# A change to a kernel

A Trainium2 kernel in Tile for eight cores. Each change is traced through the code before it is run; then its result is given, and at the end why.

## The inputs

From the reference program:

~~~python
kernel_name = 'mk_flamingo_gated_d1_seqx_r4_9703c6'
~~~

The reference program's inputs, by name, type and shape, before any split over the cores:

~~~text
x: bfloat16 [8, 256, 512]
ctx_2048: bfloat16 [8, 256, 512]
g_xattn: bfloat16 [1]
g_ffn: bfloat16 [1]
L0_xattn_ssm_kernel: bfloat16 [32, 512]
L0_xattn_D: bfloat16 [32]
L0_ffn_W1: bfloat16 [6, 2048, 512]
L0_ffn_B1: bfloat16 [6, 2048]
L0_ffn_W2: bfloat16 [6, 512, 2048]
L0_ffn_B2: bfloat16 [6, 512]
L0_ffn_LN_G: bfloat16 [5, 512]
L0_ffn_LN_B: bfloat16 [5, 512]
~~~

## The kernel

This version passes the check below.

~~~python
from concourse import mybir
import concourse.bass as bass
from concourse.ap import AP
from concourse.masks import make_identity
BF = mybir.dt.bfloat16
F32 = mybir.dt.float32
I32 = mybir.dt.int32
ALU = mybir.AluOpType
ACT = mybir.ActivationFunctionType
ALLC = ("core_a", "core_b", "hbm")
GROUPS = [list(range(8))]
NB = 6
EPS = 1e-5
MAGIC = float(0x5F3759DF)
def input_shard_spec():
    return {
        "x": (None, ALLC, None),
        "ctx_2048": (None, ALLC, None),
        "L0_xattn_ssm_kernel": (ALLC, None),
        "L0_xattn_D": (ALLC,),
        "L0_ffn_W1": (None, "hbm", ("core_a", "core_b")),
        "L0_ffn_W2": (None, None, ALLC),
    }
def view(ap, dims, offset=0):
    return AP(tensor=ap.tensor, offset=ap.offset + offset, ap=[list(ap.ap[0])] + [list(d) for d in dims])
def kernel(tc, ins, outs):
    nc = tc.nc
    W1, W2 = ins["L0_ffn_W1"], ins["L0_ffn_W2"]
    ssm = ins["L0_xattn_ssm_kernel"]
    out = outs[0]
    def rsqrt_steps(pool, v, shape, tag, dt=F32):
        y = pool.tile(shape, F32, name="nw_y" + tag)
        a = pool.tile(shape, F32, name="nw_a" + tag)
        h = pool.tile(shape, F32, name="nw_h" + tag)
        p = pool.tile(shape, F32, name="nw_p" + tag)
        r = pool.tile(shape, dt, name="nw_r" + tag)
        c = 0.375 ** 0.5
        V = nc.vector
        return r, [
            lambda: V.tensor_scalar(y[:].bitcast(I32), v.bitcast(I32), -0.5, MAGIC, ALU.mult, ALU.add),
            lambda: V.tensor_tensor(a[:], y[:], y[:], ALU.mult),
            lambda: V.scalar_tensor_tensor(h[:], a[:], c, v, ALU.mult, ALU.mult),
            lambda: V.scalar_tensor_tensor(p[:], h[:], -10.0 / 3.0 * c, h[:], ALU.add, ALU.mult),
            lambda: V.scalar_tensor_tensor(r[:], p[:], 1.875, y[:], ALU.add, ALU.mult),
        ]
    PE, ACTE, DVE, SP = mybir.EngineType.PE, mybir.EngineType.Activation, mybir.EngineType.DVE, mybir.EngineType.SP
    with (
        tc.sbuf_pool(name="const", bufs=1) as cp,
        tc.sbuf_pool(name="wb", bufs=3) as wb,
        tc.sbuf_pool(name="stage", bufs=2) as sp,
        tc.sbuf_pool(name="act", bufs=2) as ap_,
        tc.sbuf_pool(name="small", bufs=1) as sm,
        tc.psum_pool(name="psa", bufs=4) as psa,
        tc.psum_pool(name="psb", bufs=3) as psb,
        tc.psum_pool(name="pss", bufs=1) as pss,
        tc.tile_pool(name="dram", bufs=1, space=bass.MemoryType.DRAM) as dp,
        tc.manual_schedule(engines={PE, ACTE, DVE, SP}),
    ):
        nc.scalar.preload_act_table(ACT.Gelu)
        xr = cp.tile([128, 2, 512], BF, name="xr")
        cr = cp.tile([128, 2, 512], BF, name="cr")
        xf = ins["x"][:, :, :].rearrange("b r l -> (b r) l")
        cf = ins["ctx_2048"][:, :, :].rearrange("b r l -> (b r) l")
        s4 = cp.tile([4, 640], BF, name="s4")
        d4 = cp.tile([4, 1], BF, name="d4")
        T = cp.tile([128, 4, 512], BF, name="T")
        s_ = ssm[:, :]
        gg = cp.tile([128, 2], BF, name="gg")
        nc.sync.dma_start(out=cr[:], in_=cf.rearrange("(t p) l -> p t l", p=128))
        nc.scalar.dma_start(out=xr[:], in_=xf.rearrange("(t p) l -> p t l", p=128))
        nc.sync.dma_start(out=s4[:, 128:640], in_=ssm[:, :])
        nc.scalar.dma_start(out=d4[:], in_=ins["L0_xattn_D"][:].rearrange("(p o) -> p o", o=1))
        nc.sync.dma_start(out=T[:, :, 128:512], in_=AP(tensor=s_.tensor, offset=s_.offset + 1, ap=[[1, 128], [512, 4], [1, 384]]))
        for i, nm in enumerate(("g_xattn", "g_ffn")):
            g_ = ins[nm][:]
            nc.scalar.dma_start(out=gg[:, i:i + 1], in_=AP(tensor=g_.tensor, offset=g_.offset, ap=[[0, 128], [1, 1]]))
        w1n, w2n = {}, {}
        def load_w1(blk):
            w1n[blk] = sp.tile([128, 8, 128], BF, name="w1n")
            nc.sync.dma_start(out=w1n[blk][:].rearrange("p q d -> p (q d)"), in_=W1[blk].rearrange("(p q) d -> p (q d)", p=128))
        def load_w2(blk):
            w2n[blk] = sp.tile([128, 4, 256], BF, name="w2n")
            nc.sync.dma_start(out=w2n[blk][:].rearrange("p q h -> p (q h)"), in_=W2[blk].rearrange("(p q) h -> p q h", p=128))
        def load_w(blk):
            load_w1(blk)
            load_w2(blk)
        load_w1(0)
        nc.vector.memset(s4[:, 0:128], 0.0)
        ident = cp.tile([128, 128], BF, name="ident")
        make_identity(nc, ident[:])
        onesm = cp.tile([128, 128], BF, name="onesm")
        nc.vector.memset(onesm[:], 1.0 / 512.0)
        junk = pss.tile([128, 2, 128], F32, name="st")
        def warm(n):
            for _ in range(n):
                nc.tensor.matmul(junk[:, 0], lhsT=onesm[:], rhs=onesm[:], start=True, stop=True)
        warm(24)
        perm = cp.tile([128, 4, 12, 4], BF, name="perm")
        idv = ident[:].rearrange("p (b h r) -> p h r b", b=4, h=4)
        for h in range(4):
            nc.vector.tensor_copy(perm[:, h, 0:8], idv[:, h])
        nc.vector.tensor_copy(perm[:, :, 8:12].rearrange("p h r b -> p h (r b)"), perm[:, :, 0:4].rearrange("p h r b -> p h (r b)"))
        w1b, w2b = {}, {}
        def gather(dst, parts):
            with tc.collective(replica_groups=GROUPS, shared_outs=[dst[:]], sems=1) as cc:
                (recv,) = cc.sems
                inc = 0
                for d, s, rep, kw in parts:
                    inc += cc.remote_dma_broadcast_einops(d, s, remote_sem=recv, repeat=rep, **kw)
                cc.wait_inc(recv, inc, acquire=[dst[:]])
        def prep(blk, which):
            if which == 1:
                t = sp.tile([128, 4, 32, 8], BF, name="w1t")
                src = t[:].rearrange("p a j q -> p a (j q)")
                def step(i):
                    nc.vector.transpose(t[:, 2 * i:2 * i + 2].rearrange("p a j q -> p q a j"),
                                        w1n[blk][:].rearrange("p q (a i) -> p q a i", a=4)[:, :, 2 * i:2 * i + 2])
            else:
                t = sp.tile([128, 4, 2, 32, 4], BF, name="w2t")
                src = t[:].rearrange("p a e j q -> p a (e j q)")
                def step(i):
                    nc.vector.transpose(t[:, :, i].rearrange("p a j q -> p q a j"),
                                        w2n[blk][:].rearrange("p q (e a i) -> p e q a i", e=2, a=4)[:, i])
            return src, step
        def send(blk, which, src):
            w = (w1b, w2b)[which - 1]
            buf = w[blk] = wb.tile([128, 8, 4, 256], BF, name="wbuf")
            gather(buf, [(buf[32 * a:32 * a + 32], src[:, a, :], "R (b i) x -> S i R b x", dict(sizes=dict(b=4))) for a in range(4)])
        def send_first(which, t):
            w = (w1b, w2b)[which - 1]
            buf = w[0] = wb.tile([128, 8, 4, 256], BF, name="wbuf")
            gather(buf, [(buf[:].rearrange("p r b x -> p r (b x)"), t, "R p f -> S p R f", {})])
        crev = cp.tile([128, 2, 512], BF, name="crev")
        for t in range(2):
            nc.vector.tensor_copy(crev[:, t], cr[:, t, ::-1])
        nc.vector.tensor_tensor(s4[:, 128:129], s4[:, 128:129], d4[:], ALU.add)
        for h in range(4):
            sv = s4[h:h + 1, :]
            nc.sync.dma_start(out=T[:, h, 0:128], in_=AP(tensor=sv.tensor, offset=sv.offset + 1, ap=[list(sv.ap[0]), [1, 128], [1, 128]]))
        cx = [cp.tile([128, 4, 4, 48], BF, name="cx%d" % t) for t in range(2)]
        qx = [cp.tile([128, 4, 4, 48], BF, name="qx%d" % t) for t in range(2)]
        def to_feature(src, dst, t, rev, dve=True):
            for l2 in range(2):
                ps = psa.tile([128, 2, 192], F32, name="pa")
                for i in range(2):
                    lb = 2 * l2 + i
                    s = (3 - lb) if rev else lb
                    nc.tensor.matmul(ps[:, i], lhsT=src[:, t, 128 * s:128 * s + 128], rhs=perm[:].rearrange("p h r b -> p (h r b)"),
                                     start=(i == 0), stop=True, skip_group_check=True)
                o = dst[t][:, 2 * l2:2 * l2 + 2].rearrange("p l h c -> p l (h c)")
                if l2 == 0 and dve:
                    nc.vector.tensor_copy(o, ps[:])
                else:
                    nc.scalar.copy(o, ps[:])
        kv = {}
        def make_kv(eng, t, mb):
            if mb == 0:
                kv[t] = ap_.tile([128, 4, 4, 160], BF, name="kv", bufs=2)
            c0 = cx[t][:, mb, :, 0:32]
            eng.tensor_tensor(
                view(kv[t][:, mb], [[160, 4], [32, 5], [1, 32]]),
                view(c0, [[48, 4], [0, 5], [1, 32]]),
                view(c0, [[48, 4], [4, 5], [1, 32]]), ALU.mult)
        load_w2(0)
        to_feature(crev, cx, 0, True)
        to_feature(crev, cx, 1, True, dve=False)
        warm(6)
        psw = psb.tile([128, 8, 128], BF, name="pb")
        for q_ in range(8):
            nc.tensor.transpose(psw[:, q_], w1n[0][:, q_], ident[:])
        w1x = sp.tile([128, 4, 32, 8], BF, name="w1t")
        nc.scalar.copy(w1x[:], psw[:].rearrange("p q (b j) -> p b j q", b=4))
        send_first(1, w1x[:].rearrange("p b j q -> p (b j q)"))
        tg = cp.tile([128, 2], F32, name="tg")
        nc.scalar.activation(tg[:], gg[:], ACT.Tanh)
        q = cp.tile([128, 2, 512], BF, name="q")
        def q_tasks(t):
            st_ = sm.tile([128, 6], F32, name="bst%d" % t)
            mv = sm.tile([128, 2], F32, name="mv%d" % t)
            ve = sm.tile([128, 1], F32, name="ve%d" % t)
            rsg = sm.tile([128, 1], F32, name="rsg%d" % t)
            r, steps = rsqrt_steps(sm, ve[:], [128, 1], "q%d" % t)
            return [
                lambda: nc.vector.bn_stats(st_[:], xr[:, t]),
                lambda: nc.vector.bn_aggr(mv[:], st_[:]),
                lambda: nc.vector.tensor_scalar(ve[:], mv[:, 1:2], EPS, None, ALU.add),
            ] + steps + [
                lambda: nc.vector.tensor_tensor(rsg[:], r[:], tg[:, 0:1], ALU.mult),
                lambda: nc.vector.tensor_scalar(q[:, t], xr[:, t], mv[:, 0:1], rsg[:], ALU.subtract, ALU.mult),
            ]
        Q = q_tasks(0)
        Q[0]()
        for mb in range(4):
            make_kv(nc.vector, 0, mb)
            Q[mb + 1]()
        for f in Q[5:]:
            f()
        Q = q_tasks(1)
        for mb in range(4):
            make_kv(nc.gpsimd, 1, mb)
        def w2_first():
            w2x = sp.tile([128, 4, 2, 32, 4], BF, name="w2t")
            psw = psb.tile([128, 2, 4, 128], BF, name="pb")
            for e in range(2):
                for q_ in range(4):
                    nc.tensor.transpose(psw[:, e, q_], w2n[0][:, q_, 128 * e:128 * e + 128], ident[:])
                nc.scalar.copy(w2x[:, :, e], psw[:, e].rearrange("p q (k j) -> p k j q", k=4))
            send_first(2, w2x[:].rearrange("p k e j q -> p (k e j q)"))
        b1n = cp.tile([96, 128], BF, name="b1n")
        nc.sync.dma_start(out=b1n[:], in_=ins["L0_ffn_B1"][:, :].rearrange("b (g c) -> (b g) c", c=128))
        pn = cp.tile([64, 128], BF, name="pn")
        nc.sync.dma_start(out=pn[0:24], in_=ins["L0_ffn_B2"][:, :].rearrange("b (k c) -> (b k) c", c=128))
        nc.sync.dma_start(out=pn[24:44], in_=ins["L0_ffn_LN_G"][:, :].rearrange("b (k c) -> (b k) c", c=128))
        nc.sync.dma_start(out=pn[44:64], in_=ins["L0_ffn_LN_B"][:, :].rearrange("b (k c) -> (b k) c", c=128))
        load_w(1)
        b2row = cp.tile([128, 512], BF, name="b2row")
        bl = ins["L0_ffn_B2"][5:6, :]
        nc.sync.dma_start(out=b2row[:], in_=AP(tensor=bl.tensor, offset=bl.offset, ap=[[0, 128], [1, 512]]))
        def ln_state(half):
            return sm.tile([128, 2, 4, 128], BF, name="zq%d" % half)
        def ln_tasks(half, zq, blk, res):
            o = {}
            def sums():
                a = sm.tile([128, 2, 2, 128], BF, name="zs%d" % half)
                nc.vector.tensor_tensor(a[:], zq[:, :, 0:2], zq[:, :, 2:4], ALU.add)
                o["s"] = sm.tile([128, 2, 128], BF, name="zt%d" % half)
                nc.vector.tensor_tensor(o["s"][:], a[:, :, 0], a[:, :, 1], ALU.add)
            def stat():
                o["st"] = pss.tile([128, 2, 128], F32, name="st")
                nc.tensor.matmul(o["st"][:].rearrange("p a b -> p (a b)"), lhsT=onesm[:], rhs=o["s"][:].rearrange("p a b -> p (a b)"), start=True, stop=True)
            def msq():
                o["m2"] = sm.tile([128, 128], F32, name="m2%d" % half)
                nc.scalar.activation(o["m2"][:], o["st"][:, 0], ACT.Square)
            def cent():
                o["t"] = sm.tile([128, 4, 128], BF, name="lt%d" % half)
                nc.vector.tensor_tensor(o["t"][:], zq[:, 0], o["st"][:, 0].unsqueeze(1).broadcast_to([128, 4, 128]), ALU.subtract)
            def rsq():
                v = sm.tile([128, 128], F32, name="lv%d" % half)
                nc.vector.scalar_tensor_tensor(v[:], o["st"][:, 1], EPS, o["m2"][:], ALU.add, ALU.subtract)
                o["r"], steps = rsqrt_steps(sm, v[:], [128, 128], "l%d" % half, BF)
                for f in steps:
                    f()
            def norm():
                o["x"] = ap_.tile([128, 4, 128], BF, name="xh%d" % half)
                nc.vector.tensor_tensor(o["x"][:], o["t"][:], o["r"][:].unsqueeze(1).broadcast_to([128, 4, 128]), ALU.mult)
                if blk is None:
                    res[half] = o["x"]
                else:
                    res[half] = ap_.tile([128, 4, 128], BF, name="xo%d" % half)
            def aff():
                if blk is None:
                    return
                for k in range(4):
                    gc = PT[:, 24 + blk * 4 + k:25 + blk * 4 + k]
                    bc = PT[:, 44 + blk * 4 + k:45 + blk * 4 + k]
                    if k % 2 == 0:
                        nc.vector.tensor_scalar(res[half][:, k], o["x"][:, k], gc, bc, ALU.mult, ALU.add)
                    else:
                        nc.scalar.activation(res[half][:, k], o["x"][:, k], ACT.Identity, bias=bc, scale=gc)
            return dict(sums=sums, stat=stat, msq=msq, cent=cent, rsq=rsq, norm=norm, aff=aff)
        ys, att, x1, xcur, x1tok, pr = {}, {}, {}, {}, {}, {}
        first = {}
        def conv(t, lb):
            ys[t, lb] = ap_.tile([128, 4, 160], BF, name="ys", bufs=6)
            for h2 in range(2):
                y = psa.tile([128, 2, 160], F32, name="pa")
                for i in range(2):
                    for mb in range(lb + 1):
                        u = lb - mb
                        nc.tensor.matmul(y[:, i], lhsT=T[:, 2 * h2 + i, 128 * u:128 * u + 128], rhs=kv[t][:, mb, 2 * h2 + i, :],
                                         start=(i == 0 and mb == 0), stop=(mb == lb), skip_group_check=True)
                nc.scalar.copy(ys[t, lb][:, 2 * h2:2 * h2 + 2], y[:])
        def prods(t, lb):
            p = pr[t, lb] = ap_.tile([128, 4, 256], BF, name="pr", bufs=3)
            y = ys[t, lb]
            qa = qx[t][:, lb, :, 0:32]
            nc.vector.tensor_tensor(view(p[:], [[256, 4], [32, 5], [1, 32]]), view(y[:], [[160, 4], [32, 5], [1, 32]]),
                                    view(qa, [[48, 4], [0, 5], [1, 32]]), ALU.mult)
            (nc.gpsimd if t else nc.vector).tensor_tensor(view(p[:], [[256, 4], [32, 3], [1, 32]], 160), view(y[:], [[160, 4], [32, 3], [1, 32]], 32),
                                    view(qa, [[48, 4], [4, 3], [1, 32]], 4), ALU.mult)
        def combine(t, lb):
            if t not in att:
                first[t] = lb
                att[t] = psb.tile([128, 4, 128], F32, name="pb")
            p = pr[t, lb]
            o = att[t][:, lb]
            mm = [(o, xr[:, t, 128 * lb:128 * lb + 128], perm[:, :, 0:8].rearrange("p h r b -> p h (r b)"))]
            for d in range(5):
                n = (8 - d) * 4
                mm.append((view(o, [[32, 4], [1, n]], 4 * d), ident[:], p[:, :, 32 * d:32 * d + n]))
                if d:
                    mm.append((view(o, [[32, 4], [1, 4 * d]]), ident[:], p[:, :, 32 * d + n:32 * d + 32]))
            for d in range(3):
                mm.append((o, ident[:], p[:, :, 160 + 32 * d:192 + 32 * d]))
            for i, (oo, l, r) in enumerate(mm):
                nc.tensor.matmul(oo, lhsT=l, rhs=r, start=(lb == first[t] and i == 0), stop=(i == len(mm) - 1), skip_group_check=True)
        def att_out(t):
            zq = x1[t] = cp.tile([128, 2, 4, 128], BF, name="x1_%d" % t)
            av = att[t][:].rearrange("p k (r b) -> p k r b", b=4)
            nc.vector.tensor_copy(zq[:, 0].rearrange("p k (b r) -> p k r b", b=4), av)
            nc.scalar.activation(zq[:, 1].rearrange("p k (b r) -> p k r b", b=4), av, ACT.Square)
            return ln_tasks(t, zq, None, xcur)
        conv(0, 1)
        conv(0, 0)
        w2_first()
        conv(0, 2)
        to_feature(q, qx, 0, False)
        Q[0]()
        conv(0, 3)
        prods(0, 1)
        Q[1]()
        Q[2]()
        prods(0, 0)
        Q[3]()
        Q[4]()
        conv(1, 0)
        prods(0, 2)
        Q[5]()
        Q[6]()
        prods(0, 3)
        for f in Q[7:]:
            f()
        combine(0, 1)
        combine(0, 0)
        combine(0, 2)
        to_feature(q, qx, 1, False, dve=False)
        combine(0, 3)
        L = att_out(0)
        L["sums"]()
        conv(1, 1)
        L["stat"]()
        L["msq"]()
        L["cent"]()
        L["rsq"]()
        L["norm"]()
        conv(1, 2)
        prods(1, 0)
        psp = psb.tile([128, 160], BF, name="pb")
        nc.tensor.transpose(psp[:, 0:96], b1n[:], ident[0:96, 0:96])
        nc.tensor.transpose(psp[:, 96:160], pn[:], ident[0:64, 0:64])
        B1T = cp.tile([128, 96], F32, name="B1T")
        nc.scalar.copy(B1T[:], psp[:, 0:96])
        PT = cp.tile([128, 64], F32, name="PT")
        nc.scalar.copy(PT[:], psp[:, 96:160])
        conv(1, 3)
        prods(1, 1)
        prods(1, 2)
        prods(1, 3)
        def w1_phase(blk, half, at):
            h = ap_.tile([128, 16, 128], BF, name="h%d" % half, bufs=1)
            x = xcur[half]
            for hb in range(16):
                g, e = hb // 2, hb % 2
                ps = psa.tile([128, 128], F32, name="pa")
                for k in range(4):
                    nc.tensor.matmul(ps[:], lhsT=w1b[blk][:, k * 2 + g // 4, g % 4, 128 * e:128 * e + 128],
                                     rhs=x[:, k], start=(k == 0), stop=(k == 3))
                nc.scalar.activation(h[:, hb], ps[:], ACT.Gelu, bias=B1T[:, blk * 16 + hb:blk * 16 + hb + 1])
                for f in at.get(hb, ()):
                    f()
            return h
        def w2_phase(blk, half, h, at):
            zq = ln_state(half)
            x = xcur[half]
            for k in range(4):
                ps = psb.tile([128, 128], F32, name="pb")
                for hb in range(16):
                    g, e = hb // 2, hb % 2
                    nc.tensor.matmul(ps[:], lhsT=w2b[blk][:, g, k, 128 * e:128 * e + 128], rhs=h[:, hb],
                                     start=(hb == 0), stop=(hb == 15))
                nc.vector.scalar_tensor_tensor(zq[:, 0, k], ps[:], PT[:, blk * 4 + k:blk * 4 + k + 1], x[:, k],
                                               ALU.add, ALU.add)
                if k == 1:
                    nc.scalar.activation(zq[:, 1, 0:2], zq[:, 0, 0:2], ACT.Square)
                for f in at.get(k, ()):
                    f()
            L = ln_tasks(half, zq, blk, xcur)
            L["sq"] = lambda: nc.vector.tensor_tensor(zq[:, 1, 2:4], zq[:, 0, 2:4], zq[:, 0, 2:4], ALU.mult)
            return L
        def x1_tok(half):
            ps = psb.tile([128, 512], BF, name="pb")
            for k in range(4):
                nc.tensor.transpose(ps[:, 128 * k:128 * k + 128], x1[half][:, 0, k], ident[:])
            x1tok[half] = cp.tile([128, 512], BF, name="x1tok%d" % half)
            nc.scalar.copy(x1tok[half][:], ps[:])
        base, rds = {}, {}
        def make_base(half):
            ps = psb.tile([128, 512], BF, name="pb")
            for k in range(4):
                nc.tensor.transpose(ps[:, 128 * k:128 * k + 128], xcur[half][:, k], ident[:])
            t0 = sm.tile([128, 512], F32, name="bs0", bufs=1)
            nc.vector.tensor_tensor(t0[:], ps[:], b2row[:], ALU.add)
            base[half] = sm.tile([128, 512], F32, name="bs1_%d" % half, bufs=1)
            nc.vector.scalar_tensor_tensor(base[half][:], t0[:], tg[:, 1:2], x1tok[half][:], ALU.mult, ALU.add)
        def out_piece(blk, half, h, d0, dn):
            ps = psb.tile([128, dn], F32, name="pb")
            k0, kn = d0 // 128, dn // 128
            for hb in range(16):
                g, e = hb // 2, hb % 2
                nc.tensor.matmul(ps[:], lhsT=h[:, hb], rhs=w2b[blk][:, g, k0:k0 + kn, 128 * e:128 * e + 128],
                                 start=(hb == 0), stop=(hb == 15))
            ot = sm.tile([128, dn], BF, name="ot%d_%d" % (half, d0), bufs=1)
            nc.vector.scalar_tensor_tensor(ot[:], ps[:], tg[:, 1:2], base[half][:, d0:d0 + dn], ALU.mult, ALU.add)
            rd = dp.tile([4, 256, dn], BF, name="rd%d_%d" % (half, d0))
            with tc.collective(replica_groups=GROUPS, shared_outs=[rd[:, :, :]], sems=1) as cc:
                (recv,) = cc.sems
                inc = cc.remote_dma_broadcast_einops(rd[:, :, :].rearrange("b (R r) l -> b R r l", R=8), ot[:], remote_sem=recv,
                                                     repeat="R (b r) l -> S b R r l", sizes=dict(b=4))
                cc.wait_inc(recv, inc, acquire=[rd[:, :, :]])
            nc.sync.dma_start(out=out[4 * half:4 * half + 4, :, d0:d0 + dn].rearrange("b n l -> (b n) l"), in_=rd[:, :, :].rearrange("b n l -> (b n) l"))
        def sched(L):
            return {0: [L["sq"], L["sums"]] if "sq" in L else [L["sums"]], 5: [L["stat"]],
                    6: [L["msq"], L["cent"], L["rsq"], L["norm"]], 15: [L["aff"]]}
        def add(at, i, f):
            at.setdefault(i, []).append(f)
        def add_prep(a2, blk, which, k):
            if blk < NB:
                src, step = prep(blk, which)
                add(a2, k, lambda: step(0))
                add(a2, k + 1, lambda: (step(1), send(blk, which, src)))
        at = {}
        for i, lb in enumerate((0, 1, 2, 3)):
            add(at, 6 + 2 * i, lambda lb=lb: combine(1, lb))
        LB = []
        add(at, 12, lambda: LB.append(att_out(1)))
        add(at, 12, lambda: LB[0]["sums"]())
        add(at, 15, lambda: LB[0]["stat"]())
        Lprev = None
        for blk in range(NB):
            last = blk == NB - 1
            for half in range(2):
                a1, a2 = {}, {}
                if blk == 0 and half == 0:
                    a1 = at
                elif not (last and half):
                    a1 = sched(Lprev)
                if half == 0:
                    if blk == 0:
                        add_prep(a2, 1, 1, 0)
                    add_prep(a2, blk + 1, 2, 2 if blk == 0 else 0)
                else:
                    add_prep(a2, blk + 2, 1, 0)
                if half == 0 and blk + 2 < NB:
                    load_w(blk + 2)
                h = w1_phase(blk, half, a1)
                if blk == 0 and half == 0:
                    L = LB[0]
                    a2.setdefault(0, [])[:0] = [L["msq"], L["cent"]]
                    a2.setdefault(1, [])[:0] = [L["rsq"]]
                    a2.setdefault(2, [])[:0] = [L["norm"]]
                if blk == 1:
                    add(a2, 3, lambda: x1_tok(half))
                if not last:
                    Lprev = w2_phase(blk, half, h, a2)
                    continue
                make_base(half)
                for d0 in ((0,) if half == 0 else (0, 256)):
                    out_piece(blk, half, h, d0, 512 if half == 0 else 256)
~~~

## The check

Each version is built for the chip and then run in the instruction-level simulator with its race detector on. The run must end, and the outputs must be finite and agree with the reference within bounds. A version can fail by a data race, a semaphore race, a deadlock, NaN or inf, wrong values, a read of memory that it has not written, or a refusal by the build. The simulator fills memory that was never written with NaN and refuses most reads of bytes that still belong to an earlier tile. Tile gives a tile its slot at its first write; tiles of one tag take their slots in the order in which the code first writes them, while other ready work may be reordered; a deadlock over slots is found when the kernel is built.

## Change 1, to the kernel above

~~~diff
--- before.py
+++ after.py
@@ -78,13 +78,14 @@
         def load_w1(blk):
             w1n[blk] = sp.tile([128, 8, 128], BF, name="w1n")
             nc.sync.dma_start(out=w1n[blk][:].rearrange("p q d -> p (q d)"), in_=W1[blk].rearrange("(p q) d -> p (q d)", p=128))
-        def load_w2(blk):
+        def load_w2(blk, eng=nc.sync):
             w2n[blk] = sp.tile([128, 4, 256], BF, name="w2n")
-            nc.sync.dma_start(out=w2n[blk][:].rearrange("p q h -> p (q h)"), in_=W2[blk].rearrange("(p q) h -> p q h", p=128))
+            eng.dma_start(out=w2n[blk][:].rearrange("p q h -> p (q h)"), in_=W2[blk].rearrange("(p q) h -> p q h", p=128))
         def load_w(blk):
             load_w1(blk)
             load_w2(blk)
         load_w1(0)
+        load_w2(0, nc.scalar)
         nc.vector.memset(s4[:, 0:128], 0.0)
         ident = cp.tile([128, 128], BF, name="ident")
         make_identity(nc, ident[:])
@@ -136,7 +137,7 @@
         nc.vector.tensor_tensor(s4[:, 128:129], s4[:, 128:129], d4[:], ALU.add)
         for h in range(4):
             sv = s4[h:h + 1, :]
-            nc.sync.dma_start(out=T[:, h, 0:128], in_=AP(tensor=sv.tensor, offset=sv.offset + 1, ap=[list(sv.ap[0]), [1, 128], [1, 128]]))
+            (nc.sync if h < 2 else nc.gpsimd).dma_start(out=T[:, h, 0:128], in_=AP(tensor=sv.tensor, offset=sv.offset + 1, ap=[list(sv.ap[0]), [1, 128], [1, 128]]))
         cx = [cp.tile([128, 4, 4, 48], BF, name="cx%d" % t) for t in range(2)]
         qx = [cp.tile([128, 4, 4, 48], BF, name="qx%d" % t) for t in range(2)]
         def to_feature(src, dst, t, rev, dve=True):
@@ -161,7 +162,6 @@
                 view(kv[t][:, mb], [[160, 4], [32, 5], [1, 32]]),
                 view(c0, [[48, 4], [0, 5], [1, 32]]),
                 view(c0, [[48, 4], [4, 5], [1, 32]]), ALU.mult)
-        load_w2(0)
         to_feature(crev, cx, 0, True)
         to_feature(crev, cx, 1, True, dve=False)
         warm(6)
@@ -200,11 +200,11 @@
             make_kv(nc.gpsimd, 1, mb)
         def w2_first():
             w2x = sp.tile([128, 4, 2, 32, 4], BF, name="w2t")
-            psw = psb.tile([128, 2, 4, 128], BF, name="pb")
             for e in range(2):
+                psw = psb.tile([128, 4, 128], BF, name="pb")
                 for q_ in range(4):
-                    nc.tensor.transpose(psw[:, e, q_], w2n[0][:, q_, 128 * e:128 * e + 128], ident[:])
-                nc.scalar.copy(w2x[:, :, e], psw[:, e].rearrange("p q (k j) -> p k j q", k=4))
+                    nc.tensor.transpose(psw[:, q_], w2n[0][:, q_, 128 * e:128 * e + 128], ident[:])
+                nc.scalar.copy(w2x[:, :, e], psw[:].rearrange("p q (k j) -> p k j q", k=4))
             send_first(2, w2x[:].rearrange("p k e j q -> p (k e j q)"))
         b1n = cp.tile([96, 128], BF, name="b1n")
         nc.sync.dma_start(out=b1n[:], in_=ins["L0_ffn_B1"][:, :].rearrange("b (g c) -> (b g) c", c=128))
@@ -271,7 +271,7 @@
                                          start=(i == 0 and mb == 0), stop=(mb == lb), skip_group_check=True)
                 nc.scalar.copy(ys[t, lb][:, 2 * h2:2 * h2 + 2], y[:])
         def prods(t, lb):
-            p = pr[t, lb] = ap_.tile([128, 4, 256], BF, name="pr", bufs=3)
+            p = pr[t, lb] = ap_.tile([128, 4, 256], BF, name="pr", bufs=4)
             y = ys[t, lb]
             qa = qx[t][:, lb, :, 0:32]
             nc.vector.tensor_tensor(view(p[:], [[256, 4], [32, 5], [1, 32]]), view(y[:], [[160, 4], [32, 5], [1, 32]]),
@@ -297,43 +297,45 @@
         def att_out(t):
             zq = x1[t] = cp.tile([128, 2, 4, 128], BF, name="x1_%d" % t)
             av = att[t][:].rearrange("p k (r b) -> p k r b", b=4)
-            nc.vector.tensor_copy(zq[:, 0].rearrange("p k (b r) -> p k r b", b=4), av)
-            nc.scalar.activation(zq[:, 1].rearrange("p k (b r) -> p k r b", b=4), av, ACT.Square)
+            nc.scalar.copy(zq[:, 0].rearrange("p k (b r) -> p k r b", b=4), av)
+            nc.vector.tensor_tensor(zq[:, 1], zq[:, 0], zq[:, 0], ALU.mult)
             return ln_tasks(t, zq, None, xcur)
         conv(0, 1)
         conv(0, 0)
-        w2_first()
+        Q[0]()
+        to_feature(q, qx, 0, False)
         conv(0, 2)
-        to_feature(q, qx, 0, False)
-        Q[0]()
-        conv(0, 3)
         prods(0, 1)
         Q[1]()
+        conv(0, 3)
         Q[2]()
         prods(0, 0)
+        w2_first()
         Q[3]()
         Q[4]()
         conv(1, 0)
         prods(0, 2)
+        combine(0, 1)
         Q[5]()
         Q[6]()
         prods(0, 3)
+        combine(0, 0)
         for f in Q[7:]:
             f()
-        combine(0, 1)
-        combine(0, 0)
+        conv(1, 1)
         combine(0, 2)
         to_feature(q, qx, 1, False, dve=False)
         combine(0, 3)
         L = att_out(0)
         L["sums"]()
-        conv(1, 1)
+        conv(1, 2)
         L["stat"]()
         L["msq"]()
         L["cent"]()
         L["rsq"]()
         L["norm"]()
-        conv(1, 2)
+        conv(1, 3)
+        warm(16)
         prods(1, 0)
         psp = psb.tile([128, 160], BF, name="pb")
         nc.tensor.transpose(psp[:, 0:96], b1n[:], ident[0:96, 0:96])
@@ -342,7 +344,6 @@
         nc.scalar.copy(B1T[:], psp[:, 0:96])
         PT = cp.tile([128, 64], F32, name="PT")
         nc.scalar.copy(PT[:], psp[:, 96:160])
-        conv(1, 3)
         prods(1, 1)
         prods(1, 2)
         prods(1, 3)
@@ -420,11 +421,13 @@
                 add(a2, k + 1, lambda: (step(1), send(blk, which, src)))
         at = {}
         for i, lb in enumerate((0, 1, 2, 3)):
-            add(at, 6 + 2 * i, lambda lb=lb: combine(1, lb))
+            add(at, 3 + 2 * i, lambda lb=lb: combine(1, lb))
         LB = []
-        add(at, 12, lambda: LB.append(att_out(1)))
-        add(at, 12, lambda: LB[0]["sums"]())
-        add(at, 15, lambda: LB[0]["stat"]())
+        add(at, 9, lambda: LB.append(att_out(1)))
+        add(at, 9, lambda: LB[0]["sums"]())
+        add(at, 14, lambda: LB[0]["stat"]())
+        for nm in ("msq", "cent", "rsq", "norm"):
+            add(at, 15, lambda nm=nm: LB[0][nm]())
         Lprev = None
         for blk in range(NB):
             last = blk == NB - 1
@@ -443,11 +446,6 @@
                 if half == 0 and blk + 2 < NB:
                     load_w(blk + 2)
                 h = w1_phase(blk, half, a1)
-                if blk == 0 and half == 0:
-                    L = LB[0]
-                    a2.setdefault(0, [])[:0] = [L["msq"], L["cent"]]
-                    a2.setdefault(1, [])[:0] = [L["rsq"]]
-                    a2.setdefault(2, [])[:0] = [L["norm"]]
                 if blk == 1:
                     add(a2, 3, lambda: x1_tok(half))
                 if not last:
~~~

### Trace

1. The diff, hunk by hunk.
 - `load_w2` gains `eng`. Block 0's load goes to `nc.scalar`, straight after `load_w1(0)`; tag `w2n`, 2 slots.
 - The Toeplitz DMAs for h = 2, 3 move to `nc.gpsimd`; buffers `s4`, `T`.
 - The old `load_w2(0)` call goes.
 - `w2_first` takes two one-bank `pb` tiles instead of one.
 - Tag `pr` goes from 3 to 4 slots.
 - `att_out`: ScalarE copies PSUM to `zq[:, 0]`, and VectorE squares from SBUF.
 - The main sequence is reordered: `conv`, `Q`, `w2_first`, `combine`; `warm(16)` is inserted after `conv(1, 3)`.
 - The `at` table has earlier indices; `msq`..`norm` of half 1 move from `a2` into `at[15]`.

2. `load_w2(0, nc.scalar)`. `w2n[0]` is written by this DMA and read only in `w2_first`, which comes much later in the code. The pattern is a plain bf16 copy, which ScalarE's queue may issue. The next `w2n` is block 1 through `load_w(1)`, in the second slot. Block 2's load comes at blk 0, half 0, and takes block 0's slot, after the transposes in `w2_first`. The tile is named before its first read, so this closes.

3. Toeplitz on gpsimd. Can `T[:, 2:4, 0:128]` be read before it lands? `conv` reads it through `lhsT=T[:, 2 * h2 + i, 128 * u:128 * u + 128]`; the tile is the same object, so Tile tracks the DMA write against that read. The DMA also reads `s4` after VectorE's add into `s4[:, 128:129]`, again through a tile. Neither cast nor transpose is involved, so the Pool queue is legal. Columns 128:512 of `T` come from an earlier disjoint DMA.

4. `w2_first` and the `pb` slots (3). First writes in order: the w1 `psw` takes slot 0, the e=0 tile slot 1, the e=1 tile slot 2. `att[0]` at `combine(0, 1)` takes slot 0, whose only reader is the `w1x` copy, long before. `psp` takes slot 1, freed by the e=0 copy. `att[1]` at hb 3 takes slot 2, freed by the e=1 copy. The first `w2_phase` tiles then use slots freed by `att_out(0)` and the `psp` copies. [128, 4, 128] bf16 is 1 KiB, inside one bank. No circular wait arises on `pb`.

5. `pr`, 4 slots, 2 KiB each per partition: growth is one tile, 2 KiB. The four t=0 products fill the slots; `prods(1, 0)` is the fifth and needs `combine(0, 1)` done on TensorE. That combine stands earlier in the code and needs only `prods(0, 1)`, `xr` and `perm`. The sixth to eighth need `combine(0, 0)`, `(0, 2)` and `(0, 3)`, all earlier too. Closed.

6. `ys`, 6 slots: `conv(1, 2)` is the seventh and needs `prods(0, 1)` finished; `conv(1, 3)` is the eighth and needs `prods(0, 0)`. Both stand earlier on VectorE, so ScalarE's copy only waits for completed or advancing work.

7. `to_feature(q, qx, 0, False)` now precedes `conv(0, 2)`. It reads `q[:, 0]`, written by the first `Q[5:]` loop above. `prods(0, 1)` follows it, so `qx[0]` is written before its read. `qx[1]` is written by the later `to_feature(q, qx, 1, ...)` after `Q[7:]`, and before `prods(1, 0)`. Order is intact.

8. `att_out`. ScalarE reads the `att` bank and writes SBUF bf16; VectorE then reads `zq[:, 0]` twice, both from the same start partition, so the quadrants agree. The values are squares of bf16-rounded values rather than of the PSUM values, a small rounding change. `sums` reads `zq` afterwards.

9. The `at` table. `combine(1, lb)` sits at 3, 5, 7, 9; `att_out(1)` and `sums` are appended to 9 after the last combine. `stat` is at 14, and `msq, cent, rsq, norm` at 15 set `xcur[1]` before half 1's `w1_phase` reads it. The removed lines only traced the same four calls later. All `prods(1, lb)` precede hb 3.

10. `warm(16)`. It runs `nc.tensor.matmul(junk[:, 0], lhsT=onesm[:], rhs=onesm[:], start=True, stop=True)`. Which memory does `junk` own at that point? `junk = pss.tile([128, 2, 128], F32, name="st")`, and `stat` does `o["st"] = pss.tile([128, 2, 128], F32, name="st")`. The pool is `tc.psum_pool(name="pss", bufs=1)`, with one name for both.

11. Could the two tiles have separate slots? Banks: psa 4 + psb 3 + pss 1 = 8, the whole of PSUM per partition as the Trainium skill gives it. Each tile is padded to a bank, and `psb` holds several differently assigned tiles under the one name `pb`, which fit in 3 banks only if the name is the tag. So `junk` and `o["st"]` share the single slot of tag `st`.

12. Accesses of `junk` in code order: `warm(24)`, `warm(6)`, then (new) `warm(16)`. In the passing code the last is `warm(6)`, well before any `stat`, so the slot is free when `L["stat"]()` writes `o["st"]`. After the change, `L["stat"]()` for half 0 comes after `conv(1, 2)`, and `warm(16)` follows `conv(1, 3)`, behind it.

13. What does the new write do to the slot? A tile's release depends on all of its accessors, so `junk` is released only after the sixteen late matmuls. `o["st"]` gets its slot at its first write, the `stat` matmul, which therefore needs `warm(16)` to have been issued.

14. Can TensorE run `warm(16)` before `stat`? The context has `tc.manual_schedule(engines={PE, ACTE, DVE, SP})`, so TensorE's instructions keep the code's order: `stat` first, then `conv(1, 3)`, then `warm(16)`. `stat` waits for a slot held by `junk`, and `junk` waits for matmuls queued behind `stat`. That is a cycle on one engine, and no other engine can break it. The hold is over a slot, so the build finds it.

15. Might it instead appear as an access to a tile whose bytes passed to another? That would need `junk` to be released at `stat` before its last accessor; release after all accessors rules it out. A race does not arise either, since the slot is never shared in time.

16. Weighing: the moved loads, the split `pb` tile, the `at` table and the `pr` depth all close. The late `warm(16)` into `junk`, whose one-slot tag `st` is claimed by `stat` first, is certain on every schedule that keeps TensorE's order. The build is forecast to report a deadlock over the `st` slot.

Verdict before the run: it deadlocks (chance of passing: 4 in 100).

### Result

The version deadlocked.

~~~text
concourse.bass_interp.DeadlockException: Deadlock detected!
Tile w1n_1064 (needed by I-1065, InstDMACopy from kernel.py::80) is waiting for a slot of tag 'w1n' (without tag= or offset=, a tile's tag is its name) of pool 'stage' (bufs=2); all of that tag's slots are held by w1n_277, w1n_576.
Tile st_498 (needed by I-499, InstMatmult from kernel.py::230) is waiting for a slot of tag 'st' (without tag= or offset=, a tile's tag is its name) of pool 'pss' (bufs=1); all of that tag's slots are held by st_148.
If the tiles on a line above must be live at the same time, raise bufs= for their tag or give some of them another tag.
Core 0, ins I-501, InstActivation from kernel.py::233 deadlocked waiting for instruction I-499, InstMatmult from kernel.py::230 to complete in instruction I-501
Core 0, ins I-503, InstTensorTensor from kernel.py::236 deadlocked waiting for instruction I-501, InstActivation from kernel.py::233 to complete in instruction I-503
Core 0, ins I-503, InstTensorTensor from kernel.py::236 deadlocked waiting for instruction I-499, InstMatmult from kernel.py::230 to complete in instruction I-503
Core 0, ins I-505, InstTensorScalarPtr from kernel.py::239 deadlocked waiting for instruction I-499, InstMatmult from kernel.py::230 to complete in instruction I-505
Core 0, ins I-505, InstTensorScalarPtr from kernel.py::239 deadlocked waiting for instruction I-501, InstActivation from kernel.py::233 to complete in instruction I-505
Core 0, ins I-505, InstTensorScalarPtr from kernel.py::239 deadlocked waiting for instruction I-503, InstTensorTensor from kernel.py::236 to start in instruction I-505
Core 0, ins I-511, InstTensorScalarPtr from kernel.py::40 deadlocked waiting for instruction I-505, InstTensorScalarPtr from kernel.py::239 to complete in instruction I-511
Core 0, ins I-512, InstTensorTensor from kernel.py::41 deadlocked waiting for instruction I-511, InstTensorScalarPtr from kernel.py::40 to complete in instruction I-512
[cut]
~~~

## Trying a fix

Steps 12 to 14 found it: `st_148` is `junk`, and `st_498`, first written by I-499, is half 0's `o["st"]`. The `w1n_1064` line is likely block 3's load, held up behind the same stall. Each `warm` call needs its own `st` tile, which ends with that call.

~~~diff
--- before.py
+++ after.py
@@ -92,6 +92,6 @@
         onesm = cp.tile([128, 128], BF, name="onesm")
         nc.vector.memset(onesm[:], 1.0 / 512.0)
-        junk = pss.tile([128, 2, 128], F32, name="st")
         def warm(n):
+            junk = pss.tile([128, 2, 128], F32, name="st")
             for _ in range(n):
                 nc.tensor.matmul(junk[:, 0], lhsT=onesm[:], rhs=onesm[:], start=True, stop=True)
~~~

The tile of `warm(6)` ends before half 0's `stat`. The tile of `warm(16)` then waits for `msq`, `cent` and the first step of `rsq`, all earlier in code and independent of later TensorE work; half 1's `stat` follows it. PSUM stays at eight banks. The `w1n` wait should end once `prep(1, 1)` runs. The remaining risk is a fault in the reordered sequence or the `at` table that the deadlock hid; steps 4 to 9 close, so it is small. Chance of passing: 88 in 100.

The patched version passed the check.

The run confirms that the patch cures the fault for the check; it was not run on a chip. No hunk was tested alone. "Each `warm` call needs its own `st` tile" is too strong: `warm(24)` and `warm(6)` could share one, both before any `stat`. The patch gives up no part of the change, but `warm(16)` now waits for half 0's readers of `st`. Moving `warm(16)` ahead of `stat` would also break the cycle.

## Why change 1 failed

The rule is that a slot is freed only after its tile's last accessor. It is Tile's release rule, which step 13 used and the message does not spell out; that there is one slot is in `bufs=1` and in the message. In the original kernel the last use of `junk` was `warm(6)`, before any `stat`, so the slot was free in time.

On a chip. The build stops while the instructions are being ordered, so no program exists and nothing reaches a chip.

The trace in hindsight. Steps 10 to 14 decided it, and the message names the same pair. Step 5, "needs only `prods(0, 1)`, `xr` and `perm`", is false: `combine` also multiplies by `ident[:]` and, on its first call, needs a `pb` slot. Step 6, "ScalarE's copy only waits for completed or advancing work", is false for `conv(1, 3)`: its copy waits for matmuls that stand behind the stuck `stat`, and it stands behind `msq` on ScalarE. Neither touches the cause. Step 11 inferred that the name is the tag; the message states it. The `w1n` line was not foreseen. The patched version passed, so the deadlock hid no second fault that the check finds.

To carry over. When a use of a long-lived tile is added later in the code, check whether another tile of its tag is first written in between; with a full tag of which no other slot comes free, the earlier write waits for the later use, and this deadlocks when an engine's order or a chain of dependencies puts the later use behind that write.
